# A change to a kernel

A Trainium2 kernel in Tile for eight cores. Each change is traced through the code before it is run; then its result is given, and at the end why.

## The inputs

From the reference program:

~~~python
kernel_name = 'mk_flamingo_gated_d1_seqx_r4_9703c6'
~~~

The reference program's inputs, by name, type and shape, before any split over the cores:

~~~text
x: bfloat16 [8, 256, 512]
ctx_2048: bfloat16 [8, 256, 512]
g_xattn: bfloat16 [1]
g_ffn: bfloat16 [1]
L0_xattn_ssm_kernel: bfloat16 [32, 512]
L0_xattn_D: bfloat16 [32]
L0_ffn_W1: bfloat16 [6, 2048, 512]
L0_ffn_B1: bfloat16 [6, 2048]
L0_ffn_W2: bfloat16 [6, 512, 2048]
L0_ffn_B2: bfloat16 [6, 512]
L0_ffn_LN_G: bfloat16 [5, 512]
L0_ffn_LN_B: bfloat16 [5, 512]
~~~

## The kernel

This version passes the check below.

~~~python
from concourse import mybir
import concourse.bass as bass
from concourse.ap import AP
from concourse.libnrt import PhysicalAddress, get_dma_mask_from_physical
from concourse.masks import make_identity
from concourse.replica_groups import logical_to_physical_core_id
BF = mybir.dt.bfloat16
F32 = mybir.dt.float32
I32 = mybir.dt.int32
ALU = mybir.AluOpType
ACT = mybir.ActivationFunctionType
ALLC = ("core_a", "core_b", "hbm")
GROUPS = [list(range(8))]
NB = 6
EPS = 1e-5
MAGIC = float(0x5F3759DF)
def input_shard_spec():
    return {
        "x": (None, ALLC, None),
        "ctx_2048": (None, ALLC, None),
        "L0_xattn_ssm_kernel": (ALLC, None),
        "L0_xattn_D": (ALLC,),
        "L0_ffn_W1": (None, "hbm", ("core_a", "core_b")),
        "L0_ffn_W2": (None, None, ALLC),
    }
def view(ap, dims, offset=0):
    return AP(tensor=ap.tensor, offset=ap.offset + offset, ap=[list(ap.ap[0])] + [list(d) for d in dims])
def kernel(tc, ins, outs):
    nc = tc.nc
    W1, W2 = ins["L0_ffn_W1"], ins["L0_ffn_W2"]
    ssm = ins["L0_xattn_ssm_kernel"]
    out = outs[0]
    def rsqrt_steps(pool, v, shape, tag, dt=F32, scale=None):
        y = pool.tile(shape, F32, name="nw_y" + tag)
        a = pool.tile(shape, F32, name="nw_a" + tag)
        h = pool.tile(shape, F32, name="nw_h" + tag)
        p = pool.tile(shape, F32, name="nw_p" + tag)
        r = pool.tile(shape, dt, name="nw_r" + tag)
        c = 0.375 ** 0.5
        V = nc.vector
        ys_ = y if scale is None else pool.tile(shape, F32, name="nw_s" + tag)
        def scaled():
            if scale is not None:
                V.tensor_tensor(ys_[:], y[:], scale, ALU.mult)
        return r, [
            lambda: V.tensor_scalar(y[:].bitcast(I32), v.bitcast(I32), -0.5, MAGIC, ALU.mult, ALU.add),
            lambda: V.tensor_tensor(a[:], y[:], y[:], ALU.mult),
            lambda: (V.scalar_tensor_tensor(h[:], a[:], c, v, ALU.mult, ALU.mult), scaled()),
            lambda: V.scalar_tensor_tensor(p[:], h[:], -10.0 / 3.0 * c, h[:], ALU.add, ALU.mult),
            lambda: V.scalar_tensor_tensor(r[:], p[:], 1.875, ys_[:], ALU.add, ALU.mult),
        ]
    PE, ACTE, DVE, SP = mybir.EngineType.PE, mybir.EngineType.Activation, mybir.EngineType.DVE, mybir.EngineType.SP
    with (
        tc.sbuf_pool(name="const", bufs=1) as cp,
        tc.sbuf_pool(name="wb", bufs=3) as wb,
        tc.sbuf_pool(name="stage", bufs=2) as sp,
        tc.sbuf_pool(name="act", bufs=2) as ap_,
        tc.sbuf_pool(name="small", bufs=1) as sm,
        tc.psum_pool(name="psa", bufs=4) as psa,
        tc.psum_pool(name="psb", bufs=3) as psb,
        tc.psum_pool(name="pss", bufs=1) as pss,
        tc.tile_pool(name="dram", bufs=1, space=bass.MemoryType.DRAM) as dp,
        tc.manual_schedule(engines={PE, ACTE, DVE, SP}),
    ):
        xr = cp.tile([128, 2, 512], BF, name="xr")
        cr = cp.tile([128, 2, 512], BF, name="cr")
        xf = ins["x"][:, :, :].rearrange("b r l -> (b r) l")
        cf = ins["ctx_2048"][:, :, :].rearrange("b r l -> (b r) l")
        s4 = cp.tile([4, 640], BF, name="s4")
        d4 = cp.tile([4, 1], BF, name="d4")
        T = cp.tile([128, 4, 512], BF, name="T")
        s_ = ssm[:, :]
        gg = cp.tile([128, 2], BF, name="gg")
        nc.sync.dma_start(out=s4[:, 128:640], in_=ssm[:, :])
        nc.scalar.dma_start(out=d4[:], in_=ins["L0_xattn_D"][:].rearrange("(p o) -> p o", o=1))
        nc.sync.dma_start(out=cr[:, 0], in_=cf[0:128])
        nc.scalar.dma_start(out=cr[:, 1], in_=cf[128:256])
        nc.sync.dma_start(out=T[:, :, 128:256], in_=AP(tensor=s_.tensor, offset=s_.offset + 1, ap=[[1, 128], [512, 4], [1, 128]]))
        nc.scalar.dma_start(out=xr[:, 0], in_=xf[0:128])
        nc.scalar.preload_act_table(ACT.Gelu)
        w1n, w2n = {}, {}
        def load_w1(blk, eng=nc.sync):
            w1n[blk] = sp.tile([128, 8, 128], BF, name="w1n")
            eng.dma_start(out=w1n[blk][:].rearrange("p q d -> p (q d)"), in_=W1[blk].rearrange("(p q) d -> p (q d)", p=128))
        def load_w2(blk, eng=nc.sync):
            w2n[blk] = sp.tile([128, 4, 256], BF, name="w2n")
            eng.dma_start(out=w2n[blk][:].rearrange("p q h -> p (q h)"), in_=W2[blk].rearrange("(p q) h -> p q h", p=128))
        def load_w(blk, eng=nc.sync):
            load_w1(blk, eng)
            load_w2(blk, eng)
        nc.vector.memset(s4[:, 0:128], 0.0)
        ident = cp.tile([128, 128], BF, name="ident")
        make_identity(nc, ident[:])
        onesm = cp.tile([128, 128], BF, name="onesm")
        nc.vector.memset(onesm[:], 1.0 / 512.0)
        def warm(n):
            junk = psb.tile([128, 2, 128], F32, name="pb")
            for _ in range(n):
                nc.tensor.matmul(junk[:, 0], lhsT=onesm[:], rhs=onesm[:], start=True, stop=True)
        warm(24)
        perm = cp.tile([128, 4, 12, 4], BF, name="perm")
        idv = ident[:].rearrange("p (b h r) -> p h r b", b=4, h=4)
        for h in range(4):
            nc.vector.tensor_copy(perm[:, h, 0:8], idv[:, h])
        nc.vector.tensor_copy(perm[:, :, 8:12].rearrange("p h r b -> p h (r b)"), perm[:, :, 0:4].rearrange("p h r b -> p h (r b)"))
        w1b, w2b = {}, {}
        def gather(dst, parts):
            with tc.collective(replica_groups=GROUPS, shared_outs=[dst[:]], sems=1) as cc:
                (recv,) = cc.sems
                inc = 0
                for d, s, rep, kw in parts:
                    inc += cc.remote_dma_broadcast_einops(d, s, remote_sem=recv, repeat=rep, **kw)
                cc.wait_inc(recv, inc, acquire=[dst[:]])
        def prep(blk, which):
            if which == 1:
                t = sp.tile([128, 4, 32, 8], BF, name="w1t")
                src = t[:].rearrange("p a j q -> p a (j q)")
                def step(i):
                    nc.vector.transpose(t[:, 2 * i:2 * i + 2].rearrange("p a j q -> p q a j"),
                                        w1n[blk][:].rearrange("p q (a i) -> p q a i", a=4)[:, :, 2 * i:2 * i + 2])
            else:
                t = sp.tile([128, 4, 2, 32, 4], BF, name="w2t")
                src = t[:].rearrange("p a e j q -> p a (e j q)")
                def step(i):
                    nc.vector.transpose(t[:, :, i].rearrange("p a j q -> p q a j"),
                                        w2n[blk][:].rearrange("p q (e a i) -> p e q a i", e=2, a=4)[:, i])
            return src, step
        def send(blk, which, src):
            w = (w1b, w2b)[which - 1]
            buf = w[blk] = wb.tile([128, 8, 4, 256], BF, name="wbuf")
            gather(buf, [(buf[32 * a:32 * a + 32], src[:, a, :], "R (b i) x -> S i R b x", dict(sizes=dict(b=4))) for a in range(4)])
        def send_first(srcs):
            bufs = [wb.tile([128, 8, 4, 256], BF, name="wbuf") for _ in srcs]
            w1b[0], w2b[0] = bufs
            with tc.collective(replica_groups=GROUPS, shared_outs=[b[:] for b in bufs], sems=2) as cc:
                incs = [cc.remote_dma_broadcast_einops(b[:].rearrange("p r b x -> p r (b x)"), t, remote_sem=sem, repeat="R p f -> S p R f")
                        for b, t, sem in zip(bufs, srcs, cc.sems)]
                for b, sem, inc in zip(bufs, cc.sems, incs):
                    cc.wait_inc(sem, inc, acquire=[b[:]])
        nc.vector.tensor_tensor(s4[:, 128:129], s4[:, 128:129], d4[:], ALU.add)
        for h in range(4):
            sv = s4[h:h + 1, :]
            (nc.gpsimd if h % 2 else nc.sync).dma_start(out=T[:, h, 0:128], in_=AP(tensor=sv.tensor, offset=sv.offset + 1, ap=[list(sv.ap[0]), [1, 128], [1, 128]]))
        nc.sync.dma_start(out=T[:, :, 256:512], in_=AP(tensor=s_.tensor, offset=s_.offset + 129, ap=[[1, 128], [512, 4], [1, 256]]))
        g_ = ins["g_xattn"][:]
        nc.sync.dma_start(out=gg[:, 0:1], in_=AP(tensor=g_.tensor, offset=g_.offset, ap=[[0, 128], [1, 1]]))
        load_w1(0)
        load_w2(0)
        nc.sync.dma_start(out=xr[:, 1], in_=xf[128:256])
        g_ = ins["g_ffn"][:]
        nc.sync.dma_start(out=gg[:, 1:2], in_=AP(tensor=g_.tensor, offset=g_.offset, ap=[[0, 128], [1, 1]]))
        cx = [cp.tile([128, 4, 4, 48], BF, name="cx%d" % t) for t in range(2)]
        qx = [cp.tile([128, 4, 4, 48], BF, name="qx%d" % t) for t in range(2)]
        def to_feature(src, dst, t, rev, dve=True, late=None):
            for l2 in range(2):
                ps = psa.tile([128, 2, 192], F32, name="pa")
                for i in range(2):
                    lb = 2 * l2 + i
                    s = (3 - lb) if rev else lb
                    nc.tensor.matmul(ps[:, i], lhsT=src[:, t, 128 * s:128 * s + 128], rhs=perm[:].rearrange("p h r b -> p (h r b)"),
                                     start=(i == 0), stop=True, skip_group_check=True)
                o = dst[t][:, 2 * l2:2 * l2 + 2].rearrange("p l h c -> p l (h c)")
                if late is not None:
                    late.append(lambda o=o, ps=ps: nc.scalar.copy(o, ps[:]))
                elif l2 == 0 and dve:
                    nc.vector.tensor_copy(o, ps[:])
                else:
                    nc.scalar.copy(o, ps[:])
        kv = {}
        def make_kv(eng, t, mb):
            if mb == 0:
                kv[t] = ap_.tile([128, 4, 4, 160], BF, name="kv", bufs=2)
            c0 = cx[t][:, mb, :, 0:32]
            eng.tensor_tensor(
                view(kv[t][:, mb], [[160, 4], [32, 5], [1, 32]]),
                view(c0, [[48, 4], [0, 5], [1, 32]]),
                view(c0, [[48, 4], [4, 5], [1, 32]]), ALU.mult)
        crev = cp.tile([128, 2, 512], BF, name="crev")
        for t in range(2):
            nc.vector.tensor_copy(crev[:, t], cr[:, t, ::-1])
        to_feature(crev, cx, 0, True)
        to_feature(crev, cx, 1, True, dve=False)
        warm(8)
        tg = cp.tile([128, 2], F32, name="tg")
        q = cp.tile([128, 2, 512], BF, name="q")
        def q_tasks(t):
            st_ = sm.tile([128, 6], F32, name="bst%d" % t)
            mv = sm.tile([128, 2], F32, name="mv%d" % t)
            ve = sm.tile([128, 1], F32, name="ve%d" % t)
            r, steps = rsqrt_steps(sm, ve[:], [128, 1], "q%d" % t, scale=tg[:, 0:1])
            return [
                lambda: nc.vector.bn_stats(st_[:], xr[:, t]),
                lambda: nc.vector.bn_aggr(mv[:], st_[:]),
                lambda: nc.vector.tensor_scalar(ve[:], mv[:, 1:2], EPS, None, ALU.add),
            ] + steps + [
                lambda: None,
                lambda: nc.vector.tensor_scalar(q[:, t], xr[:, t], mv[:, 0:1], r[:], ALU.subtract, ALU.mult),
            ]
        firsts = []
        def w1_first():
            w1x = sp.tile([128, 4, 32, 8], BF, name="w1t")
            firsts.append(w1x[:].rearrange("p b j q -> p (b j q)"))
            for i, copy in enumerate((nc.scalar.copy, nc.vector.tensor_copy)):
                psw = psb.tile([128, 8, 64], BF, name="pb")
                p0 = 64 * i
                for q_ in range(8):
                    nc.tensor.transpose(psw[:, q_], w1n[0][p0:p0 + 64, q_], ident[p0:p0 + 64, p0:p0 + 64])
                copy(w1x[:, 2 * i:2 * i + 2], psw[:].rearrange("p q (b j) -> p b j q", b=2))
        Q = q_tasks(0)
        make_kv(nc.vector, 0, 0)
        make_kv(nc.vector, 0, 1)
        Q[0]()
        for f in Q[1:5]:
            f()
        make_kv(nc.gpsimd, 0, 2)
        make_kv(nc.gpsimd, 0, 3)
        for mb in range(4):
            make_kv(nc.gpsimd, 1, mb)
        def w2_first():
            w2x = sp.tile([128, 4, 2, 32, 4], BF, name="w2t")
            for e in range(2):
                psw = psb.tile([128, 4, 128], BF, name="pb")
                for q_ in range(4):
                    nc.tensor.transpose(psw[:, q_], w2n[0][:, q_, 128 * e:128 * e + 128], ident[:])
                nc.scalar.copy(w2x[:, :, e], psw[:].rearrange("p q (k j) -> p k j q", k=4))
            firsts.append(w2x[:].rearrange("p k e j q -> p (k e j q)"))
        b1n = cp.tile([96, 128], BF, name="b1n")
        nc.sync.dma_start(out=b1n[:], in_=ins["L0_ffn_B1"][:, :].rearrange("b (g c) -> (b g) c", c=128))
        pn = cp.tile([64, 128], BF, name="pn")
        nc.sync.dma_start(out=pn[0:24], in_=ins["L0_ffn_B2"][:, :].rearrange("b (k c) -> (b k) c", c=128))
        nc.sync.dma_start(out=pn[24:44], in_=ins["L0_ffn_LN_G"][:, :].rearrange("b (k c) -> (b k) c", c=128))
        nc.sync.dma_start(out=pn[44:64], in_=ins["L0_ffn_LN_B"][:, :].rearrange("b (k c) -> (b k) c", c=128))
        load_w1(1)
        def ln_state(half):
            return sm.tile([128, 2, 4, 128], BF, name="zq%d" % half)
        def ln_tasks(half, zq, blk, res):
            o = {}
            def sums():
                a = sm.tile([128, 2, 2, 128], BF, name="zs%d" % half)
                nc.vector.tensor_tensor(a[:], zq[:, :, 0:2], zq[:, :, 2:4], ALU.add)
                o["s"] = sm.tile([128, 2, 128], BF, name="zt%d" % half)
                nc.vector.tensor_tensor(o["s"][:], a[:, :, 0], a[:, :, 1], ALU.add)
            def stat1(i):
                t_ = (psb, pss)[i].tile([128, 128], F32, name=("pb", "st")[i])
                o["mean" if i == 0 else "msq"] = t_[:]
                for k in range(4):
                    nc.tensor.matmul(t_[:], lhsT=onesm[:], rhs=zq[:, i, k], start=(k == 0), stop=(k == 3))
            def stat():
                o["st"] = pss.tile([128, 2, 128], F32, name="st")
                o["mean"], o["msq"] = o["st"][:, 0], o["st"][:, 1]
                nc.tensor.matmul(o["st"][:].rearrange("p a b -> p (a b)"), lhsT=onesm[:], rhs=o["s"][:].rearrange("p a b -> p (a b)"), start=True, stop=True)
            def msq():
                o["m2"] = sm.tile([128, 128], F32, name="m2%d" % half)
                nc.scalar.activation(o["m2"][:], o["mean"], ACT.Square)
            def cent(eng=nc.vector):
                o["t"] = sm.tile([128, 4, 128], BF, name="lt%d" % half)
                if eng is nc.gpsimd:
                    m1 = sm.tile([128, 128], F32, name="m1%d" % half)
                    nc.scalar.copy(m1[:], o["mean"])
                    o["mean"] = m1[:]
                eng.tensor_tensor(o["t"][:], zq[:, 0], o["mean"].unsqueeze(1).broadcast_to([128, 4, 128]), ALU.subtract)
            def rsq():
                v = sm.tile([128, 128], F32, name="lv%d" % half)
                nc.vector.scalar_tensor_tensor(v[:], o["msq"], EPS, o["m2"][:], ALU.add, ALU.subtract)
                o["r"], steps = rsqrt_steps(sm, v[:], [128, 128], "l%d" % half, BF)
                for f in steps:
                    f()
            def rsq_cent():
                o["t"] = sm.tile([128, 4, 128], BF, name="lt%d" % half)
                v = sm.tile([128, 128], F32, name="lv%d" % half)
                nc.vector.scalar_tensor_tensor(v[:], o["msq"], EPS, o["m2"][:], ALU.add, ALU.subtract)
                o["r"], steps = rsqrt_steps(sm, v[:], [128, 128], "l%d" % half, BF)
                for k in range(5):
                    if k < 4:
                        nc.vector.tensor_tensor(o["t"][:, k], zq[:, 0, k], o["mean"], ALU.subtract)
                    steps[k]()
            def norm():
                o["x"] = ap_.tile([128, 4, 128], BF, name="xh%d" % half)
                nc.vector.tensor_tensor(o["x"][:], o["t"][:], o["r"][:].unsqueeze(1).broadcast_to([128, 4, 128]), ALU.mult)
                if blk is None:
                    res[half] = o["x"]
                else:
                    res[half] = ap_.tile([128, 4, 128], BF, name="xo%d" % half)
            def aff():
                if blk is None:
                    return
                for k in range(4):
                    gc = PT[:, 24 + blk * 4 + k:25 + blk * 4 + k]
                    bc = PT[:, 44 + blk * 4 + k:45 + blk * 4 + k]
                    if k % 2 == 0:
                        nc.vector.tensor_scalar(res[half][:, k], o["x"][:, k], gc, bc, ALU.mult, ALU.add)
                    else:
                        nc.scalar.activation(res[half][:, k], o["x"][:, k], ACT.Identity, bias=bc, scale=gc)
            return dict(sums=sums, stat=stat, stat1=stat1, msq=msq, cent=cent, rsq=rsq, rsq_cent=rsq_cent, norm=norm, aff=aff)
        ys, att, x1, xcur, x1tok, pr = {}, {}, {}, {}, {}, {}
        first = {}
        def conv(t, lb, late=None):
            ys[t, lb] = ap_.tile([128, 4, 160], BF, name="ys", bufs=6)
            for h2 in range(2):
                y = (psa if lb else psb).tile([128, 2, 160], F32, name="pa" if lb else "pb")
                for i in range(2):
                    for mb in range(lb + 1):
                        u = lb - mb
                        n = 144 if mb and t else 160
                        nc.tensor.matmul(y[:, i, 0:n], lhsT=T[:, 2 * h2 + i, 128 * u:128 * u + 128], rhs=kv[t][:, mb, 2 * h2 + i, 0:n],
                                         start=(i == 0 and mb == 0), stop=(mb == lb), skip_group_check=True)
                evac = lambda h2=h2, y=y: nc.scalar.copy(ys[t, lb][:, 2 * h2:2 * h2 + 2], y[:])
                late.append(evac) if late is not None else evac()
        def prods(t, lb, mid=()):
            p = pr[t, lb] = ap_.tile([128, 4, 288], BF, name="pr", bufs=4)
            y = ys[t, lb]
            qa = qx[t][:, lb, :, 0:32]
            if mid:
                mid[0]()
            nc.vector.tensor_tensor(view(p[:], [[288, 4], [32, 5], [1, 32]]), view(y[:], [[160, 4], [32, 5], [1, 32]]),
                                    view(qa, [[48, 4], [0, 5], [1, 32]]), ALU.mult)
            if mid:
                mid[1]()
            n = 4 if t else 3
            (nc.gpsimd if t else nc.vector).tensor_tensor(view(p[:], [[288, 4], [32, n], [1, 32]], 160), view(y[:], [[160, 4], [32, n], [1, 32]], 32),
                                    view(qa, [[48, 4], [4, n], [1, 32]], 4), ALU.mult)
        def combine(t, lb):
            if t not in att:
                first[t] = lb
                att[t] = psb.tile([128, 4, 128], F32, name="pb")
            p = pr[t, lb]
            o = att[t][:, lb]
            mm = [(o, xr[:, t, 128 * lb:128 * lb + 128], perm[:, :, 0:8].rearrange("p h r b -> p h (r b)"))]
            for d in range(5):
                n = (8 - d) * 4
                mm.append((view(o, [[32, 4], [1, n]], 4 * d), ident[:], p[:, :, 32 * d:32 * d + n]))
                if d:
                    mm.append((view(o, [[32, 4], [1, 4 * d]]), ident[:], p[:, :, 32 * d + n:32 * d + 32] if d < 4 or not t else p[:, :, 256:272]))
            if t:
                s3 = ap_.tile([128, 4, 32], BF, name="s3", bufs=2)
                nc.vector.tensor_tensor(s3[:], p[:, :, 160:192], p[:, :, 192:224], ALU.add)
                nc.vector.tensor_tensor(p[:, :, 160:192], s3[:], p[:, :, 224:256], ALU.add)
            for d in range(1 if t else 3):
                mm.append((o, ident[:], p[:, :, 160 + 32 * d:192 + 32 * d]))
            for i, (oo, l, r) in enumerate(mm):
                nc.tensor.matmul(oo, lhsT=l, rhs=r, start=(lb == first[t] and i == 0), stop=(i == len(mm) - 1), skip_group_check=True)
        def att_out(t):
            zq = x1[t] = cp.tile([128, 2, 4, 128], BF, name="x1_%d" % t)
            av = att[t][:].rearrange("p k (r b) -> p k r b", b=4)
            (nc.vector.tensor_copy if t else nc.scalar.copy)(zq[:, 0].rearrange("p k (b r) -> p k r b", b=4), av)
            nc.vector.tensor_tensor(zq[:, 1], zq[:, 0], zq[:, 0], ALU.mult)
            return ln_tasks(t, zq, None, xcur)
        conv(0, 0)
        nc.scalar.activation(tg[:, 0:1], gg[:, 0:1], ACT.Tanh)
        for f in Q[5:]:
            f()
        conv(0, 1)
        conv(0, 2)
        w1_first()
        to_feature(q, qx, 0, False)
        load_w2(1, nc.scalar)
        conv(0, 3)
        for lb in range(4):
            prods(0, lb)
        conv(1, 0)
        combine(0, 0)
        w2_first()
        send_first(firsts)
        for lb in range(1, 4):
            combine(0, lb)
        Q = q_tasks(1)
        for f in Q[:9]:
            f()
        L = att_out(0)
        early = {w: prep(1, w) for w in (1, 2)}
        Q[9]()
        conv(1, 1)
        L["stat1"](0)
        L["msq"]()
        L["cent"](nc.gpsimd)
        L["stat1"](1)
        conv(1, 2)
        to_feature(q, qx, 1, False, dve=False)
        conv(1, 3)
        nc.scalar.activation(tg[:, 1:2], gg[:, 1:2], ACT.Tanh)
        psp = psb.tile([128, 160], BF, name="pb")
        nc.tensor.transpose(psp[:, 0:96], b1n[:], ident[0:96, 0:96])
        nc.tensor.transpose(psp[:, 96:160], pn[:], ident[0:64, 0:64])
        B1T = cp.tile([128, 96], F32, name="B1T")
        nc.scalar.copy(B1T[:], psp[:, 0:96])
        PT = cp.tile([128, 64], F32, name="PT")
        nc.scalar.copy(PT[:], psp[:, 96:160])
        L["rsq"]()
        L["norm"]()
        prods(1, 0)
        prods(1, 1)
        prods(1, 2)
        prods(1, 3)
        def w1_phase(blk, half, at):
            h = ap_.tile([128, 16, 128], BF, name="h%d" % half, bufs=1)
            x = xcur[half]
            for hb in range(16):
                g, e = hb // 2, hb % 2
                ps = psa.tile([128, 128], F32, name="pa")
                for k in range(4):
                    nc.tensor.matmul(ps[:], lhsT=w1b[blk][:, k * 2 + g // 4, g % 4, 128 * e:128 * e + 128],
                                     rhs=x[:, k], start=(k == 0), stop=(k == 3))
                nc.scalar.activation(h[:, hb], ps[:], ACT.Gelu, bias=B1T[:, blk * 16 + hb:blk * 16 + hb + 1])
                for f in at.get(hb, ()):
                    f()
            return h
        def w2_phase(blk, half, h, at):
            zq = ln_state(half)
            x = xcur[half]
            for k in range(4):
                ps = psb.tile([128, 128], F32, name="pb")
                for hb in range(16):
                    g, e = hb // 2, hb % 2
                    nc.tensor.matmul(ps[:], lhsT=w2b[blk][:, g, k, 128 * e:128 * e + 128], rhs=h[:, hb],
                                     start=(hb == 0), stop=(hb == 15))
                nc.vector.scalar_tensor_tensor(zq[:, 0, k], ps[:], PT[:, blk * 4 + k:blk * 4 + k + 1], x[:, k],
                                               ALU.add, ALU.add)
                if k == 1:
                    nc.scalar.activation(zq[:, 1, 0:2], zq[:, 0, 0:2], ACT.Square)
                for f in at.get(k, ()):
                    f()
            L = ln_tasks(half, zq, blk, xcur)
            L["sq"] = lambda: nc.vector.tensor_tensor(zq[:, 1, 2:4], zq[:, 0, 2:4], zq[:, 0, 2:4], ALU.mult)
            return L
        base, rds = {}, {}
        def make_xb(half):
            t0 = sm.tile([128, 4, 128], F32, name="bs0", bufs=1)
            xb = sm.tile([128, 4, 128], BF, name="xb%d" % half, bufs=1)
            for k in range(4):
                nc.vector.tensor_scalar(t0[:, k], xcur[half][:, k], PT[:, (NB - 1) * 4 + k:(NB - 1) * 4 + k + 1], tg[:, 1:2], ALU.add, ALU.mult)
            nc.vector.tensor_tensor(xb[:], t0[:], x1[half][:, 0], ALU.add)
            base[half] = xb
        def make_base(half):
            ps = psb.tile([128, 512], BF, name="pb")
            for k in range(4):
                nc.tensor.transpose(ps[:, 128 * k:128 * k + 128], base[half][:, k], ident[:])
            base[half] = sm.tile([128, 512], BF, name="bs1_%d" % half, bufs=1)
            nc.vector.tensor_copy(base[half][:], ps[:])
        def out_piece(blk, half, h, d0, dn, cc):
            ps = psb.tile([128, dn], F32, name="pb")
            k0, kn = d0 // 128, dn // 128
            for hb in range(16):
                g, e = hb // 2, hb % 2
                nc.tensor.matmul(ps[:], lhsT=h[:, hb], rhs=w2b[blk][:, g, k0:k0 + kn, 128 * e:128 * e + 128],
                                 start=(hb == 0), stop=(hb == 15))
            if d0 == 0 and half == 0:
                make_base(half)
            ot = sm.tile([128, dn], BF, name="ot%d_%d" % (half, d0), bufs=1)
            nc.vector.scalar_tensor_tensor(ot[:], ps[:], tg[:, 1:2], base[half][:, d0:d0 + dn], ALU.mult, ALU.add)
            return half, d0, dn, ot
        def send_out(pieces, cc):
            core0 = lambda arm: PhysicalAddress.from_phys(logical_to_physical_core_id(arm.logical - arm.logical % 8, 0))
            mask = lambda a, b: get_dma_mask_from_physical(a.phys, b.phys)
            for arm in tc.SwitchCoreId([mybir.EngineType.Pool, SP], n=128):
                to = core0(arm)
                for i, (half, d0, dn, ot) in enumerate(pieces):
                    cc.remote_dma(rds[0][:, i, arm.logical % 8], ot[:], remote_sem=cc.sems[i], pid=to.pnc, routing_id=to.rid,
                                  dma_engine_mask=mask(arm.pa, to))
                if arm.logical % 8 == 0:
                    total = sum(mask(PhysicalAddress.from_phys(arm.pa.host_device_id * 8 + c), to).bit_count() for c in range(8))
                    for i in range(len(pieces)):
                        cc.wait_inc(cc.sems[i], total, acquire=[rds[0][:, i]])
                    for i, (half, d0, dn, ot) in enumerate(pieces):
                        for b in range(4):
                            nc.sync.dma_start(out=out[4 * half + b, :, d0:d0 + dn].rearrange("(R r) l -> r R l", R=8),
                                              in_=rds[0][32 * b:32 * b + 32, i])
        def sched(L):
            return {0: [L["sq"], L["sums"]] if "sq" in L else [L["sums"]], 7: [L["stat"]],
                    8: [L["msq"], L["cent"], L["rsq"], L["norm"]], 15: [L["aff"]]}
        def add(at, i, f):
            at.setdefault(i, []).append(f)
        def add_prep(a2, blk, which, k):
            if blk < NB:
                src, step = prep(blk, which)
                add(a2, k, lambda: step(0))
                add(a2, k + 1, lambda: (step(1), send(blk, which, src)))
        at = {}
        for i in range(4):
            add(at, 7 + i, lambda i=i: combine(1, i))
            if i:
                w, j = ((2, 0), (1, 0), (1, 1))[i - 1]
                add(at, 7 + i, lambda w=w, j=j: early[w][1](j))
        LB = []
        add(at, 10, lambda: LB.append(att_out(1)))
        add(at, 10, lambda: LB[0]["sums"]())
        Lprev = None
        for blk in range(NB - 1):
            for half in range(2):
                a1, a2 = {}, {}
                if blk == 0 and half == 0:
                    a1 = at
                else:
                    a1 = sched(Lprev)
                if half == 0:
                    if blk == 0:
                        for nm in ("stat", "msq", "rsq_cent", "norm"):
                            add(a2, 0, lambda nm=nm: LB[0][nm]())
                        add(a2, 1, lambda: send(1, 1, early[1][0]))
                    else:
                        add_prep(a2, blk + 1, 2, 0)
                else:
                    if blk == 0:
                        add(a1, 6, lambda: (early[2][1](1), send(1, 2, early[2][0])))
                    add_prep(a2, blk + 2, 1, 0)
                if half == 0 and blk == 0:
                    add(a2, 0, lambda: load_w(2, nc.scalar))
                elif half == 0 and blk + 2 < NB:
                    load_w(blk + 2)
                h = w1_phase(blk, half, a1)
                Lprev = w2_phase(blk, half, h, a2)
        blk = NB - 1
        rds[0] = w2b[blk - 1][:].rearrange("p r k x -> p (r k x)").rearrange("p (i r x) -> p i r x", i=4, r=8)
        with tc.collective(replica_groups=GROUPS, shared_outs=[rds[0]], sems=4) as cc:
            pieces = []
            for half in range(2):
                a1 = sched(Lprev) if half == 0 else {}
                add(a1, 2, lambda: make_xb(half))
                if half:
                    add(a1, 12, lambda: make_base(half))
                h = w1_phase(blk, half, a1)
                for d0 in (0, 256):
                    pieces.append(out_piece(blk, half, h, d0, 256, cc))
            send_out(pieces, cc)
~~~

## The check

Each version is built for the chip and then run in the instruction-level simulator with its race detector on. The run must end, and the outputs must be finite and agree with the reference within bounds. A version can fail by a data race, a semaphore race, a deadlock, NaN or inf, wrong values, a read of memory that it has not written, or a refusal by the build. The simulator fills memory that was never written with NaN and refuses most reads of bytes that still belong to an earlier tile. Tile gives a tile its slot at its first write; tiles of one tag take their slots in the order in which the code first writes them, while other ready work may be reordered; a deadlock over slots is found when the kernel is built.

## Change 1, to the kernel above

~~~diff
--- before.py
+++ after.py
@@ -75,7 +75,7 @@
         nc.scalar.dma_start(out=d4[:], in_=ins["L0_xattn_D"][:].rearrange("(p o) -> p o", o=1))
         nc.sync.dma_start(out=cr[:, 0], in_=cf[0:128])
         nc.scalar.dma_start(out=cr[:, 1], in_=cf[128:256])
-        nc.sync.dma_start(out=T[:, :, 128:256], in_=AP(tensor=s_.tensor, offset=s_.offset + 1, ap=[[1, 128], [512, 4], [1, 128]]))
+        nc.sync.dma_start(out=T[:, :, 128:256], in_=AP(tensor=s_.tensor, offset=s_.offset + 128, ap=[[-1, 128], [512, 4], [1, 128]]))
         nc.scalar.dma_start(out=xr[:, 0], in_=xf[0:128])
         nc.scalar.preload_act_table(ACT.Gelu)
         w1n, w2n = {}, {}
@@ -140,8 +140,8 @@
         nc.vector.tensor_tensor(s4[:, 128:129], s4[:, 128:129], d4[:], ALU.add)
         for h in range(4):
             sv = s4[h:h + 1, :]
-            (nc.gpsimd if h % 2 else nc.sync).dma_start(out=T[:, h, 0:128], in_=AP(tensor=sv.tensor, offset=sv.offset + 1, ap=[list(sv.ap[0]), [1, 128], [1, 128]]))
-        nc.sync.dma_start(out=T[:, :, 256:512], in_=AP(tensor=s_.tensor, offset=s_.offset + 129, ap=[[1, 128], [512, 4], [1, 256]]))
+            (nc.gpsimd if h % 2 else nc.sync).dma_start(out=T[:, h, 0:128], in_=AP(tensor=sv.tensor, offset=sv.offset + 128, ap=[list(sv.ap[0]), [-1, 128], [1, 128]]))
+        nc.sync.dma_start(out=T[:, :, 256:512], in_=AP(tensor=s_.tensor, offset=s_.offset + 256, ap=[[-1, 128], [512, 4], [1, 256]]))
         g_ = ins["g_xattn"][:]
         nc.sync.dma_start(out=gg[:, 0:1], in_=AP(tensor=g_.tensor, offset=g_.offset, ap=[[0, 128], [1, 1]]))
         load_w1(0)
@@ -175,12 +175,9 @@
                 view(kv[t][:, mb], [[160, 4], [32, 5], [1, 32]]),
                 view(c0, [[48, 4], [0, 5], [1, 32]]),
                 view(c0, [[48, 4], [4, 5], [1, 32]]), ALU.mult)
-        crev = cp.tile([128, 2, 512], BF, name="crev")
-        for t in range(2):
-            nc.vector.tensor_copy(crev[:, t], cr[:, t, ::-1])
-        to_feature(crev, cx, 0, True)
-        to_feature(crev, cx, 1, True, dve=False)
-        warm(8)
+        to_feature(cr, cx, 0, False)
+        to_feature(cr, cx, 1, False, dve=False)
+        warm(4)
         tg = cp.tile([128, 2], F32, name="tg")
         q = cp.tile([128, 2, 512], BF, name="q")
         def q_tasks(t):
~~~

### Trace

1. The hunks, in order.
 - Hunk 1: the load of `T[:, :, 128:256]` from `ssm` changes its offset from 1 to 128 and its first step from `[1, 128]` to `[-1, 128]`.
 - Hunk 2a: the four loads of `T[:, h, 0:128]` from the SBUF tile `s4` change offset 1 to 128 and step 1 to -1 (sync for even h, gpsimd for odd h).
 - Hunk 2b: the load of `T[:, :, 256:512]` changes offset 129 to 256 and its first step to -1.
 - Hunk 3: `crev` and its two Vector copies go. `to_feature` reads `cr` with `rev=False`, and `warm(8)` becomes `warm(4)`.
 - No tag, pool, semaphore or PSUM shape is altered. SBUF use falls by the 2 KiB per partition of `crev`.

2. Old meaning of T. With k the SSM kernel row, `s4` holds 128 zeros and then k[0..511]. The old first block is T[p,h,j] = s4[h, 1+p+j] = k[p+j-127]. The second is k[1+p+j], which equals k[128+p+j-127]. The third, with j from 0 to 255, is k[129+p+j] = k[256+p+j-127]. So old T[p,h,128u+j] = k[128u+j+p-127].

3. New meaning of T. First block: s4[h, 128-p+j] = k[j-p]. Second: k[128-p+j]. Third: k[256-p+j], covering u = 2 and u = 3. All have the form k[128u+j-p], so the three blocks agree with each other.

4. Which time stands on partition p of `cx`? In the old code with lb = 0, s = 3 and crev[128*3+p] = cr[511-384-p] = cr[127-p]. With lb = 2, s = 1 and crev[128+p] = cr[383-p] = cr[256+127-p]. The old time was 128*lb+127-p. The new branch `s = (3 - lb) if rev else lb` gives s = lb, so the time is 128*lb+p. For lb = 3 this reads columns 384..511, inside 512.

5. The convolution line is `lhsT=T[:, 2 * h2 + i, 128 * u:128 * u + 128], rhs=kv[t][:, mb, ...]` with `u = lb - mb`. It sums over p, the input time, and outputs at j. The lag must be 128*lb+j minus the time of kv on p.
 - Old: 128u+j-(127-p) = 128u+j+p-127, matching step 2.
 - New: 128u+j-p, matching step 3.
 - Trips: lb=0, mb=0 gives k[j-p], zero for p>j through the zero part of `s4`. lb=2, mb=1 gives k[128+j-p]. lb=3, mb=0 gives k[384+j-p], the upper half of the third block. Causality holds, and the flip is made on both sides.

6. Is anything else dependent on the reversed order? `make_kv` multiplies cx by shifted copies of cx in the column direction (`[4, 5]` steps over `[48, 4]`), on the same partition, so partition order is immaterial. `prods` uses `ys` and `qx`. `ys` has output time j on its partitions, as before, and `to_feature(q, qx, 0, False)` was already unreversed. No other line names `crev`, and no remaining call passes True for `rev`.

7. Bounds of the negative walks.
 - Second block: the lowest index is 128-127 = 1 and the highest is 128+127 = 255, in a 512-element row. For h = 3 the base is 1536, so the top is 1791, inside 2048.
 - Third block: lowest 256-127 = 129, highest 256+255 = 511, exactly the last element of the row.
 - First block: lowest 128-127 = 1, highest 128+127 = 255, inside the 640 columns of `s4`.
 - These element ranges are the same as the old ones (1..255, 129..511, 1..255), so no byte is newly touched.

8. Does the D term still land? `nc.vector.tensor_tensor(s4[:, 128:129], s4[:, 128:129], d4[:], ALU.add)` adds D at k[0]. New T[p,h,j] reads s4 index 128 where j = p, the diagonal, which is lag 0. The second and third blocks read unmodified DRAM but never lag 0, as their least lags are 1 and 129. D is included exactly once.

9. Does the reader of `s4` wait for its writers? They are the DMA into columns 128:640, `nc.vector.memset(s4[:, 0:128], 0.0)` and the add at column 128, all earlier in the code. Tile tracks these through the tile access history. If a tracker took a negative step as an extent growing upward from 128, it could miss the memset of 0:128. The add at column 128, however, is on Vector and later than that memset in the same program, and the DMA's first element is column 128. Vector is strict FIFO by the Trainium skill's PSUM page, so a wait on the completed add would follow the memset. The suspicion has no printed line in its support.

10. Are the operands legal for DMA? Each innermost run stays `[1, 128]` or `[1, 256]` in bf16, contiguous, 256 or 512 bytes. The negative step sits in an outer dimension. The SBUF source keeps `list(sv.ap[0])` as dim 0 with one partition, and later dims stay inside that partition's row, which is what the Trainium skill's DMA page demands. A source may overlap itself. The destinations are plain slices of T.
 - Descriptors: 128*4 runs for the second block over up to 16 engines is about 32 each, far from 65,535.
 - The Trainium skill does not say whether a DMA pattern may step backwards. Negative steps do occur in this code in `cr[:, t, ::-1]`, but on Vector. This remains the one open point, a possible refusal by the builder.

11. The matmul on `cr`: `lhsT=src[:, t, 128 * s:128 * s + 128]` is bf16 SBUF, [128,128], as `crev` was. Both halves of `cr` are written by the sync and scalar loads before the first read. Tile makes the TensorE read wait on them directly, in place of the Vector copy. `cr` is in a bufs=1 pool under its own name and nothing overwrites it.

12. `warm(4)` makes one `pb` tile, as `warm(8)` did, with `start=True` on every matmul. The rotation of the three `pb` slots is unchanged, since each call makes one tile. The junk is never read. The two removed Vector copies have no other reader, so no wait loses its increment.

13. Numbers: the same products are summed in fp32 over permuted partitions. The `n = 144 if mb and t else 160` limits act on columns and are unaffected. The first matmul of each PSUM group still covers all 160 columns (mb = 0).

14. Weighing. The Hankel matrix with reversed input becomes a Toeplitz matrix with natural input, and steps 2 to 5 agree at every u. No slot, wait or bound changes. The riskiest new access is the backward walk of `s4` and `ssm` by DMA. Its bounds close through `offset=sv.offset + 128` with `[-1, 128]`, whose lowest index is 1. The residual risk is a builder refusal of a negative step, which no printed line shows. The forecast is a pass.

Verdict before the run: it passes the check (chance of passing: 71 in 100).

### Result

The version was refused by the build.

~~~text
ValueError: I-132: neuron-cc cannot compile the DMA traced at kernel.py:93. Its source access pattern on L0_xattn_ssm_kernel is [[-1, 128], [512, 4], [1, 128]] ([step, count] in elements, after Bass reshaped it to match the other side), starting at element 128. Dim 0 has a step of -1, and only a later dim may step backwards through DRAM. Issue one DMA for each step of dim 0, or copy in forward order and reorder afterwards (a matmul with a flipped identity reverses the partitions of finite values).
~~~

## Trying a fix

The message refuses the `ssm` source `[[-1, 128], [512, 4], [1, 128]]` at element 128: dim 0 steps backwards through DRAM. That is hunk 1's load of `T[:, :, 128:256]`. Hunk 2b repeats the slip at offset 256. Hunk 2a walks the SBUF tile `s4` backwards in the dim that feeds the partitions of `T`; the message does not name it, but all three blocks must share one order. Step 10 left this refusal open. The natural-order `cx` still needs k[128u+j-p] on partition p. Forward loads give k[128u+j+p-127], which is that row on partition 127-p. So the loads go forward again, and a matmul with a flipped identity reverses the partitions of each head of `T` before `conv` reads it. Reversing `cr` instead would undo the change.

~~~diff
--- before.py
+++ after.py
@@ -76,5 +76,5 @@
         nc.sync.dma_start(out=cr[:, 0], in_=cf[0:128])
         nc.scalar.dma_start(out=cr[:, 1], in_=cf[128:256])
-        nc.sync.dma_start(out=T[:, :, 128:256], in_=AP(tensor=s_.tensor, offset=s_.offset + 128, ap=[[-1, 128], [512, 4], [1, 128]]))
+        nc.sync.dma_start(out=T[:, :, 128:256], in_=AP(tensor=s_.tensor, offset=s_.offset + 1, ap=[[1, 128], [512, 4], [1, 128]]))
         nc.scalar.dma_start(out=xr[:, 0], in_=xf[0:128])
         nc.scalar.preload_act_table(ACT.Gelu)
@@ -141,6 +141,6 @@
         for h in range(4):
             sv = s4[h:h + 1, :]
-            (nc.gpsimd if h % 2 else nc.sync).dma_start(out=T[:, h, 0:128], in_=AP(tensor=sv.tensor, offset=sv.offset + 128, ap=[list(sv.ap[0]), [-1, 128], [1, 128]]))
-        nc.sync.dma_start(out=T[:, :, 256:512], in_=AP(tensor=s_.tensor, offset=s_.offset + 256, ap=[[-1, 128], [512, 4], [1, 256]]))
+            (nc.gpsimd if h % 2 else nc.sync).dma_start(out=T[:, h, 0:128], in_=AP(tensor=sv.tensor, offset=sv.offset + 1, ap=[list(sv.ap[0]), [1, 128], [1, 128]]))
+        nc.sync.dma_start(out=T[:, :, 256:512], in_=AP(tensor=s_.tensor, offset=s_.offset + 129, ap=[[1, 128], [512, 4], [1, 256]]))
         g_ = ins["g_xattn"][:]
         nc.sync.dma_start(out=gg[:, 0:1], in_=AP(tensor=g_.tensor, offset=g_.offset, ap=[[0, 128], [1, 1]]))
@@ -179,4 +179,10 @@
         to_feature(cr, cx, 1, False, dve=False)
         warm(4)
+        flip = cp.tile([128, 128], BF, name="flip")
+        nc.vector.tensor_copy(flip[:], ident[:, ::-1])
+        for h in range(4):
+            pt = psa.tile([128, 512], F32, name="pa")
+            nc.tensor.matmul(pt[:], lhsT=flip[:], rhs=T[:, h], start=True, stop=True)
+            (nc.scalar.copy if h % 2 else nc.vector.tensor_copy)(T[:, h], pt[:])
         tg = cp.tile([128, 2], F32, name="tg")
         q = cp.tile([128, 2, 512], BF, name="q")
~~~

The three loads are again those of the passing kernel, so no DMA steps backwards. Each flip moves bf16 values times one plus zeros, so `T` stays exact if finite. A `pt` tile of 512 fp32 fills one bank, and the pools still take 4 + 3 + 1 = 8. `flip` adds 256 bytes per partition where `crev` freed 2 KiB. The in-place rewrite of `T` comes after the matmul's read in any case, since the copy reads the `pt` that the matmul writes. A pass is likely. Chance of passing: 90 in 100.

The patched version passed the check.

The run confirms that the build accepts forward loads and that reversing `T` by matmul keeps the outputs within bounds; the patched version was not run on a chip. The patch cures the fault for the check. It gives up loading the Toeplitz blocks directly, for four matmuls, four copies and `flip`. The backward `s4` loads were never tried alone, so whether they had to go is unproven. Flipping each 128-column block of `cr`, with the forward loads kept, would bring back the reversed order of `cx`.

## Why change 1 failed

The deciding rule comes from the build's message: a DMA's source pattern may step backwards through DRAM in a later dim, but not in dim 0. Before the change, both `ssm` loads and the `s4` loads walked forward, and the reversal was made on chip by the Vector copies into `crev`. Bounds and values are not at issue, since the backward walks cover the same elements as the forward ones.

On a chip. The build refuses this version, so no program exists and nothing reaches a chip.

The trace in hindsight. Step 10 reached the right place and named a refusal by the builder as the one open point. Step 14 then forecast a pass because "no printed line shows" such a refusal. The precedent that step 10 cited, `cr[:, t, ::-1]`, is a Vector read and says nothing about a DMA.

The step also did not separate the two kinds of source. It spoke of the negative step as lying "in an outer dimension", without noting that in the two `ssm` loads it is dim 0, while in the `s4` loads it is dim 1, behind `list(sv.ap[0])`. The printed lines show this difference. They also show the passing kernel walking `ssm` forward and paying two Vector copies for `crev`, which hints at the limit without proving it.

The arithmetic of steps 2 to 7 holds on recount. The patched version rests on it too: it keeps the natural-order `cx` of step 4 and brings `T` to the form of step 3 on chip. Step 14 also says that no wait changes. That is false, as step 11 shows: the TensorE reads in `to_feature` now wait directly on the loads of `cr`, in place of the Vector copies into `crev`. The refusal does not come from this.

To carry over. When a change turns a DMA's DRAM source round, look at which dim carries the negative step: the build's message refuses it in dim 0 and allows it only in a later dim, however correct the indices are.
